# A change to a kernel

A Trainium2 kernel in raw Bass. Each change is traced through the code before it is run; then its result is given, and at the end why.

## The inputs

From the reference program:

~~~python
kernel_name = 'mk_seq_preln_d2_jaxref_r4_9938b0'
~~~

The reference program's inputs, by name, type and shape:

~~~text
L0_attn_x: float32 [4, 1024, 256]
L0_attn_W_qkv: float32 [256, 768]
L0_attn_W_out: float32 [256, 256]
L0_ffn_gate_w: float32 [256, 8]
L0_ffn_gate_b: float32 [8]
L0_ffn_rw1: float32 [8, 256, 512]
L0_ffn_rb1: float32 [8, 512]
L0_ffn_rw2: float32 [8, 256, 512]
L0_ffn_rb2: float32 [8, 512]
L0_ffn_rw3: float32 [8, 512, 256]
L0_ffn_rb3: float32 [8, 256]
L0_ffn_sw1: float32 [2, 256, 512]
L0_ffn_sb1: float32 [2, 512]
L0_ffn_sw2: float32 [2, 256, 512]
L0_ffn_sb2: float32 [2, 512]
L0_ffn_sw3: float32 [2, 512, 256]
L0_ffn_sb3: float32 [2, 256]
L1_attn_wq: float32 [256, 256]
L1_attn_bq: float32 [256]
L1_attn_wk: float32 [256, 256]
L1_attn_bk: float32 [256]
L1_attn_wv: float32 [256, 256]
L1_attn_bv: float32 [256]
L1_attn_wo: float32 [256, 256]
L1_attn_bo: float32 [256]
L1_attn_gamma: float32 [256]
L1_attn_beta: float32 [256]
L1_ffn_gate_w: float32 [256, 8]
L1_ffn_experts: float32 [8, 256, 256]
~~~

## The kernel

This version passes the check below. Parts that the changes do not touch are left out, as marked.

~~~python
import concourse.bass as bass
from concourse import mybir
from contextlib import ExitStack, contextmanager
F32 = mybir.dt.float32
F32R = mybir.dt.float32r
BF16 = mybir.dt.bfloat16
F16 = mybir.dt.float16
U32 = mybir.dt.uint32
I32 = mybir.dt.int32
ALU = mybir.AluOpType
ACT = mybir.ActivationFunctionType
AX = mybir.AxisListType
P = 128
B, S, D = 4, 1024, 256
N = B * S
T = N // P
TB = S // P
KD = D // P
# ... lines 19 to 22 left out
ONE = 1
# ... lines 24 to 28 left out
        self.ctx, self.ins = ctx, ins
    def pool_dma(self, count):
        taken, self.unused = self.unused[:count], self.unused[count:]
        return taken
class Chain:
    def __init__(self, eng, sem):
        self.eng, self.sem, self.count = eng, sem, ONE
# ... lines 36 to 40 left out
def phase(nc):
    sems = []
    with ExitStack() as e:
        def semaphore(name):
            sem = e.enter_context(nc.semaphore(name))
            sems.append(sem)
            return sem
        def begin():
            def start(eng, share):
                for sem in share:
                    eng.sem_clear(sem)
                for sem in share:
                    eng.sem_inc(sem, ONE)
            with nc.Block() as block:
                @block.sync
                def _(sp):
                    start(sp, sems[0::4])
                @block.scalar
                def _(act):
                    start(act, sems[1::4])
                @block.vector
                def _(dve):
                    start(dve, sems[2::4])
                @block.gpsimd
                def _(pool):
                    start(pool, sems[3::4])
            return e.enter_context(nc.Block())
        yield e, semaphore, begin
def setup(nc, g):
    c = g.ctx
    sb = lambda name, shape, dt=F32: c.enter_context(nc.sbuf_tensor(name, shape, dt))
# ... lines 72 to 75 left out
    g.ident = sb("ident", [P, P])
    g.unused = [c.enter_context(nc.semaphore(f"pool_dma{n}")) for n in range(24)]
    g.bank2 = [c.enter_context(nc.psum_tensor(f"banks{i}", [P, 1024], F32)) for i in range(4)]
    g.bank = [g.bank2[i // 2][:, 512 * (i % 2):512 * (i % 2 + 1)] for i in range(8)]
# ... lines 80 to 83 left out
        self.step, self.var_ready, self.std_ready, self.rstd_ready = [sem(n) for n in (
            "stat_step", "var_ready", "std_ready", "rstd_ready")]
# ... lines 86 to 89 left out
        at = ONE + 4 * n
# ... lines 91 to 113 left out
def window_attention(nc, g):
# ... lines 115 to 117 left out
    NU = NH // HU
    R = P // HU
    W2 = 2 * WIN
    Q = P // 2
    QB = P // R
    HO = NU // 2
    with phase(nc) as (e, semaphore, begin):
        sb = lambda n, shape, dt=F32: e.enter_context(nc.sbuf_tensor(f"wa_{n}", shape, dt))
        sem = lambda n: semaphore(f"wa_{n}")
# ... lines 127 to 152 left out
        w_in, const = sem("w_in"), sem("const")
# ... lines 154 to 160 left out
        s_done, max_ready, ex_ready, prob_ready, probT_done, probT_ready, out_done = [sem(n) for n in (
            "s_done", "max_ready", "ex_ready", "prob_ready", "probT_done", "probT_ready", "out_done")]
        oT_ready, rsum_ready, onT_ready, on_ready, y_done, x_ready, stats_ready = [sem(n) for n in (
            "oT_ready", "rsum_ready", "onT_ready", "on_ready", "y_done", "x_ready", "stats_ready")]
        b_s, b_pt, b_o, b_m = [g.bank[2 * n:2 * n + 2] for n in range(4)]
        block = begin()
        half = lambda n: slice(n * Q, (n + 1) * Q)
        @block.sync
        def _(sp):
            def load_x(b):
                src = g.ins["L0_attn_x"][b].rearrange("(t p) d -> p t d", p=P)
                sp.dma_start(g.x[:, b * TB:(b + 1) * TB, :], src).then_inc(x_in[b], 16)
            load_x(0)
            sp.dma_start(wqkv[:], g.ins["L0_attn_W_qkv"].rearrange("(k p) n -> p k n", p=P)).then_inc(wqkv_in, 16)
            for b in range(1, B):
                load_x(b)
            wo_rows = g.ins["L0_attn_W_out"].rearrange("(k c m i d) n -> k i m d c n", k=KD, c=HO, i=HP, d=DH)
            for j in range(HU):
                for m in range(2):
                    at = R * j + DH * m
                    sp.dma_start(wo[at:at + DH], wo_rows[j // HP, j % HP, m]).then_inc(w_in, 16)
# ... lines 182 to 495 left out
            def transposes(r, c, u):
                n, k = UP * (2 * r + c) + u, u % 2
                pe.wait_ge(prob_ready, ONE + n + 1)
                if c > 0 or u >= 2:
                    pe.wait_ge(probT_ready, ONE + n - 1)
                for j in range(HU):
                    last = nc.tensor.transpose(b_pt[k][:, P * j:P * (j + 1)], prob[k][:, j, :], g.ident[:])
                last.then_inc(probT_done, 1)
# ... lines 504 to 534 left out
class SharedTiles:
    LOADS = 3 + 2 + 4
    def __init__(self, nc, g, e, project):
        _, _, H = g.ins["L0_ffn_sw1"].shape
        sb = lambda name, shape, dt=F32: e.enter_context(nc.sbuf_tensor(f"m0_{name}", shape, dt))
# ... lines 540 to 558 left out
def normalised_tiles(nc, g, gate, gate_b, logits, rows_out, xnT_out, shared):
    E = logits.shape[2]
    C, HALVES = 4, 2
    STEPS, TH = T // C, C // HALVES
    with phase(nc) as (e, semaphore, begin):
        sb = lambda n, shape, dt=F32: e.enter_context(nc.sbuf_tensor(f"np_{n}", shape, dt))
        sem = lambda n: semaphore(f"np_{n}")
# ... lines 566 to 578 left out
        block = begin()
        b_tp = [g.bank[2 * u:2 * u + 2] for u in range(2)]
        b_g, b_l = g.bank[4:6], g.bank[6:8]
        half = lambda h: slice(TH * P * h, TH * P * (h + 1))
        @block.sync
        def _(sp):
            sp.wait_ge(gate_zero, ONE + 2)
            sp.dma_start(gw[:, :, 0:E], gate.rearrange("(k p) e -> p k e", p=P)).then_inc(gate_in, 16)
            sp.dma_start(gb[0:E], gate_b.rearrange("(e o) -> e o", o=1)).then_inc(gate_in, 16)
            rows = rows_out.rearrange("(i c p) d -> i p c d", c=C, p=P)
            shared.load_weights(sp, g.ins, 0, shared_in)
            for i in range(STEPS):
                sp.wait_ge(xn_ready, ONE + C * (i + 1))
                sp.dma_start(rows[i], xn[i % 2][:]).then_inc(rows_kept[i % 2], 16)
                if i:
                    sp.wait_ge(lo_ready, ONE + HALVES * i)
                    sp.dma_start(xnT_out[i - 1], part_of(i - 1)[:].bitcast(F32)).then_inc(parts_kept, 16)
            sp.wait_ge(lo_ready, ONE + HALVES * STEPS)
            sp.dma_start(xnT_out[STEPS - 1], part_of(STEPS - 1)[:].bitcast(F32)).then_inc(parts_kept, 16)
            sp.wait_ge(shared_in, ONE + 16 * shared.LOADS)
# ... lines 599 to 649 left out
        def _(pool):
            nc.gpsimd.memset(gw[:], 0.0).then_inc(gate_zero, 1)
            nc.gpsimd.memset(gb[:], 0.0).then_inc(gate_zero, 1)
            for i in range(STEPS):
                for h in range(HALVES):
                    pool.wait_ge(xnT_ready, ONE + HALVES * i + h + 1)
                    nc.gpsimd.tensor_copy(part_of(i)[:, 0, :, half(h)], xnT[i % 2][:, :, half(h)]).then_inc(hi_ready, 1)
        @block.tensor
        def _(pe):
            def transposes(i):
                for h in range(HALVES):
                    if i >= 2:
                        pe.wait_ge(xnT_ready, ONE + HALVES * (i - 2) + h + 1)
                    for c in range(TH):
                        t = TH * h + c
                        pe.wait_ge(xn_ready, ONE + C * i + t + 1)
                        for k in range(KD):
                            at = P * (KD * c + k)
                            last = nc.tensor.transpose(b_tp[i % 2][h][:, at:at + P], xn[i % 2][:, t, P * k:P * (k + 1)], g.ident[:])
                    last.then_inc(xnT_done, 1)
# ... lines 670 to 691 left out
def shared_expert(nc, g, n, xnT_parts, shared, project, slot, route=None, weights=(), gather=None, weight=None):
    ins = g.ins
    SH, _, H = ins["L0_ffn_sw1"].shape
    KH, C = H // P, 512
    NC, TC = N // C, C // P
    SL = 2 * TC
    with phase(nc) as (e, semaphore, begin):
        sb = lambda name, shape, dt=F32: e.enter_context(nc.sbuf_tensor(f"sh{n}_{name}", shape, dt))
        sem = lambda name: semaphore(f"sh{n}_{name}")
# ... lines 701 to 711 left out
        routed_in, x_ready, stats_ready = sem("routed_in"), sem("x_ready"), sem("stats_ready")
        xnT_in = [sem(f"xnT_in{s}") for s in range(2)]
        bT_done, bT_ready, step, consts_set = [sem(a) for a in ("bT_done", "bT_ready", "step", "consts_set")]
        w_hi, w_ready = sem("w_hi"), sem("w_ready")
        p1_done, p2_done, silu_ready, glu_ready, hi_ready, lo_ready, y_done, y_added = [sem(a) for a in (
            "p1_done", "p2_done", "silu_ready", "glu_ready", "hi_ready", "lo_ready", "y_done", "y_added")]
        b_p1, b_p2, b_y2 = g.bank[0:2], g.bank[2:4], g.bank[4:6]
        b_y = [b_y2[q // 2][:, D * (q % 2):D * (q % 2 + 1)] for q in range(TC)]
# ... lines 720 to 722 left out
        if route is not None:
            logits, block_e, block_f, source = route
            E, NB = logits.shape[2], block_e.shape[1]
# ... lines 726 to 729 left out
            earlier, all_rows = sb("earlier", [P, P], BF16), sb("all_rows", [P, P], BF16)
# ... lines 731 to 739 left out
            token = sb("token", [P, T])
# ... lines 741 to 747 left out
        block = begin()
# ... lines 749 to 751 left out
        def _(sp):
            if route is not None:
                sp.wait_ge(shared.parts_kept, 16 * NC)
                for kept in shared.rows_kept:
                    sp.wait_ge(kept, 16 * NC // 2)
            else:
                sp.wait_ge(w_ready, ONE + 2)
                project.load(sp, ins, routed_in)
                sp.wait_ge(routed_in, ONE + 16 * project.LOADS)
            for tile, src in weights:
                sp.dma_start(tile, src).then_inc(routed_in, 16)
            sp.wait_ge(routed_in, ONE + 16 * len(weights))
# ... lines 764 to 791 left out
        def _(dve):
# ... lines 793 to 814 left out
            def added(c):
                for q in range(TC):
                    xt = g.x[:, bass.ds(c * TC + q, 1), :].rearrange("p o d -> p (o d)")
                    dve.wait_ge(y_done, ONE + c * TC + 2 * (q // 2) + 2)
                    nc.vector.scalar_tensor_tensor(xt, b_y[q], 1.0 / SH, xt, ALU.mult, ALU.add).then_inc(y_added, 1)
# ... lines 820 to 853 left out
            def weighed(k):
                along(nc.vector.tensor_tensor(pick[:], taken[k][:], p[:], ALU.mult))
                along(nc.vector.tensor_reduce(weight[k][:], pick[:], axis=AX.X, op=ALU.add))
# ... lines 857 to 914 left out
            def hot(i):
                k, t0 = i // (T // TG), TG * (i % (T // TG))
                if i >= HOT:
                    dve.wait_ge(inverse_done, ONE + i - HOT + 1)
                for a in range(TG):
                    t = t0 + a
                    nc.vector.tensor_scalar(pos_hot[:, i % HOT, a], positions[:], pos_f[k][:, t:t + 1], None, ALU.is_equal)
                    last = nc.vector.tensor_scalar(blk_hot[:, i % HOT, a], block_ids[:], blk_f[k][:, t:t + 1], token[:, t:t + 1],
                                                   ALU.is_equal, ALU.mult)
                last.then_inc(hot_ready, 1)
# ... lines 925 to 1038 left out
def routed_blocks(nc, g, rows, source, sorted_out, block_e, w1, w2, shared, xnT_parts):
    ins = g.ins
    E, _, H = ins["L0_ffn_rw1"].shape
    KH, NB = H // P, block_e.shape[1]
    PAIRS = NB // 2
    with phase(nc) as (e, semaphore, begin):
        sb = lambda n, shape, dt=F32: e.enter_context(nc.sbuf_tensor(f"rb_{n}", shape, dt))
        sem = lambda n: semaphore(f"rb_{n}")
# ... lines 1047 to 1056 left out
        w_in, b_in, b3_in, b_done, b_ready = [sem(n) for n in ("w_in", "b_in", "b3_in", "b_done", "b_ready")]
        shared_in = sem("shared_in")
        xb_in, kept = g.pool_dma(2), [sem(f"kept{s}") for s in range(2)]
# ... lines 1060 to 1062 left out
        silu_ready, glu_ready, y_done, y_ready = [sem(n) for n in ("silu_ready", "glu_ready", "y_done", "y_ready")]
        b_x, b_p1, b_p2, b_y, b_b = g.bank[0:5]
        block = begin()
        @block.sync
        def _(sp):
# ... lines 1068 to 1071 left out
            dst = sorted_out.rearrange("(j p) d -> j p d", p=P)
# ... lines 1073 to 1088 left out
        def _(pool):
            for j in range(NB):
                if j >= 2:
                    pool.wait_ge(xT_done, ONE + j - 1)
                nc.gpsimd.indirect_dma_start(out=xb[j % 2][:], out_offset=None, in_=rows,
                                             in_offset=bass.IndirectOffsetOnAxis(ap=source[:, j:j + 1], axis=0)
                                             ).then_inc(xb_in[j % 2], 16)
        @block.vector
        def _(dve):
            def expert(j):
# ... lines 1099 to 1135 left out
            def step(s, j, used):
# ... lines 1137 to 1151 left out
        def _(act):
            def expert(j):
# ... lines 1154 to 1172 left out
        def _(pe):
            def expert(j):
# ... lines 1175 to 1228 left out
def mixture0(nc, g, project):
    ins = g.ins
    E, _, H = ins["L0_ffn_rw1"].shape
    NB, NC = 2 * T + E - 1, N // 512
    dram = lambda n, shape: nc.dram_tensor(n, shape, F32, kind="Internal").ap()
    rows, sorted_out = dram("normalised_rows", [N, D]), dram("sorted_out", [NB * P, D])
    xnT_parts = dram("xnT_parts", [NC, P, 2, KD, N // NC])
    with ExitStack() as e:
        sb = lambda n, shape, dt=F32: e.enter_context(nc.sbuf_tensor(f"m0_{n}", shape, dt))
# ... lines 1238 to 1243 left out
        with nc.sbuf_tensor("m0_w1", [P, E, KD, H], F32) as w1, nc.sbuf_tensor("m0_w2", [P, E, KD, H], F32) as w2:
# ... lines 1245 to 1254 left out
BL = 32
HR = P // 2
ST = 3 * DH
NP = T // 2
SLOTS = 3
# ... lines 1260 to 1263 left out
        at = HR * h + DH * b
# ... lines 1265 to 1268 left out
        at = HR * h + DH * b
# ... lines 1270 to 1278 left out
        at = [W * n for n in range(4)] + [3 * W + 2 * KD, 3 * W + 2 * KD + QT * DH, 3 * W + 2 * KD + QT * DH + D]
# ... lines 1280 to 1293 left out
def project_groups(nc, g, project, parts, values, x_kept, qs, ks, v):
    ins = g.ins
    with phase(nc) as (e, semaphore, begin):
        sb = lambda n, shape, dt=F32: e.enter_context(nc.sbuf_tensor(f"pg_{n}", shape, dt))
        sem = lambda n: semaphore(f"pg_{n}")
# ... lines 1299 to 1310 left out
        b_t, b_q, b_k, b_v = [g.bank[2 * n:2 * n + 2] for n in range(4)]
        block = begin()
# ... lines 1313 to 1315 left out
        def _(sp):
# ... lines 1317 to 1322 left out
            def keep(r, s):
                i = 2 * r + s
                for n in range(2):
                    for part, (tile, ready) in enumerate(((hi, hi_ready), (lo, lo_ready))):
                        sp.wait_ge(ready, ONE + 4 * i + 2 * n + 2)
                        dst = parts[n][part].rearrange("i (m p) t -> i p m t", m=KD)
# ... lines 1329 to 1355 left out
        def _(pool):
# ... lines 1357 to 1369 left out
            for a in range(SLOTS):
                residual(2 * a)
                pool.wait_ge(xn_bo_ready, ONE + 4 * (2 * a + 1))
                for h in range(2):
                    rows = slice(HR * h + BL, HR * h + HR)
# ... lines 1375 to 1442 left out
            def transposes(r, s):
                i = 2 * r + s
                pe.wait_ge(xn_ready, ONE + 2 * i + 2)
                pe.wait_ge(xnT_ready, ONE + 2 * r)
                for h in range(2):
                    for k in range(KD):
                        last = nc.tensor.transpose(b_t[s][:, P * (KD * h + k):P * (KD * h + k + 1)],
                                                   xn[s][h][:, P * k:P * (k + 1)], g.ident[:])
                last.then_inc(xnT_done, 1)
# ... lines 1452 to 1484 left out
def group_attention(nc, g, parts, values, x_kept, qs, ks, v, gamma, beta, gw, gate):
    ins = g.ins
    HALF = L // 2
    HQ = QT // 2
# ... lines 1489 to 1494 left out
    RING = 3
# ... lines 1496 to 1511 left out
        pair, at = (s - LAG) // (2 * UB) - 1, (s - LAG) % (2 * UB)
# ... lines 1513 to 1526 left out
    with phase(nc) as (e, semaphore, begin):
        sb = lambda n, shape, dt=F32: e.enter_context(nc.sbuf_tensor(f"ga_{n}", shape, dt))
        sem = lambda n: semaphore(f"ga_{n}")
# ... lines 1530 to 1538 left out
        ends_in, scaled_ready, x_ready, beta_ready = [sem(n) for n in ("ends_in", "scaled_ready", "x_ready", "beta_ready")]
# ... lines 1540 to 1542 left out
        w_in, nmax_zero = sem("w_in"), sem("nmax_zero")
# ... lines 1544 to 1549 left out
        b_s, b_t, b_o = g.bank2[0:2], g.bank[4:4 + RING], g.bank[7]
        block = begin()
        loads = [(h, n, b) for h in range(2) for n in range(2) for b in range(3)] + [(h, 2, 0) for h in range(2)]
        def max_parts(b, h):
# ... lines 1554 to 1556 left out
            for n in range(2):
                dst = q_cols[at:at + 1, 2 * gp + n].rearrange("o (q j p) -> o q j p", q=HQ, p=BL)
# ... lines 1559 to 1606 left out
        def _(pool):
            for s in range(2):
                nc.gpsimd.memset(nmax[s][:].bitcast(F32), 0.0).then_inc(nmax_zero, 1)
            for b in range(BLOCKS):
                pool.wait_ge(rows_ready, ONE + b + 1)
                for dst, src in max_parts(b, 1):
                    nc.gpsimd.dma_start(dst, src).then_inc(max_in[1][b % 2], 16)
            pool.wait_ge(ends_in, ONE + 16 * 3)
            for i in range(READY // 4):
                pool.wait_ge(x_ready, ONE + 4 * i + 4)
                four = g.x[:, 4 * i:4 * i + 4, :]
                nc.gpsimd.tensor_tensor(four, four, beta[:].unsqueeze(1).broadcast_to([P, 4, D]), ALU.add).then_inc(beta_ready, 1)
        @block.vector
        def _(dve):
            dve.wait_ge(nmax_zero, ONE + 2)
            nc.vector.memset(closing.eps[:], LN_EPS)
            def new_x(i):
                for t in range(4 * i, 4 * i + 4):
                    nc.vector.scalar_tensor_tensor(g.x[:, t, :], g.x[:, t, :], g.mean[:, t:t + 1], gamma[:],
                                                   ALU.subtract, ALU.mult).then_inc(scaled_ready, 1)
                dve.wait_ge(xb_in[4 * i // QUARTER], ONE + 16)
                dve.wait_ge(scaled_ready, ONE + 4 * i + 4)
                for t in range(4 * i, 4 * i + 4):
                    nc.vector.scalar_tensor_tensor(g.x[:, t, :], g.x[:, t, :], g.rstd[:, t:t + 1], kept_tiles(qs, t, 1)[:, 0],
                                                   ALU.mult, ALU.add).then_inc(x_ready, 1)
# ... lines 1632 to 1635 left out
            for s in range(STEPS):
                for kind, arg in step_uses(s):
# ... lines 1638 to 1650 left out
                    elif kind == "context":
# ... lines 1652 to 1654 left out
                        nc.vector.tensor_tensor(ctxn[:].rearrange("p n q d -> p q n d"), src[:, :, :, 0:DH],
                                                rsum[:].unsqueeze(3).broadcast_to([P, QT, NG, DH]), ALU.mult).then_inc(use_read, 1)
# ... lines 1657 to 1677 left out
        def _(act):
            def weights(back, n):
# ... lines 1680 to 1684 left out
                nc.scalar.activation(probT[k % SETS][2 * h + n][:], b_t[ring_place["weights", w] % RING][:], ACT.Exp, scale=SCALE).then_inc(exp_ready, 1)
            def outputs(b):
# ... lines 1687 to 1689 left out
                nc.scalar.activation(o[b % 2][:], b_o[:], ACT.Copy).then_inc(o_ready, 1)
            def context_copy(m):
                act.wait_ge(cT_done, ONE + m + 1)
                for h in range(2):
                    src = b_t[ring_place["contextT", m] % RING][:, 2 * P * h:2 * P * (h + 1)].rearrange("p (n a t) -> p n a t", a=A, t=GT)
                    nc.scalar.activation(ctxT[:, h].rearrange("p a n t -> p n a t"), src, ACT.Copy).then_inc(ctxT_ready, 1)
# ... lines 1696 to 1707 left out
        def _(pe):
# ... lines 1709 to 1720 left out
            def scores(s, kh):
                c, h, n, q = score_unit(s)
                a, rows = c % SLOTS, slice(HR * h, HR * h + ST)
# ... lines 1724 to 1726 left out
            def scores_T(back, n):
# ... lines 1728 to 1730 left out
                rows = slice(HR * h, HR * h + ST + 1)
# ... lines 1732 to 1734 left out
                bank = ring_bank(ring_place["weights", w])
                nc.tensor.matmul(bank[:], ks[a][rows, 2 * gp + n, P * kt:P * (kt + 1)],
                                 qs[a][rows, 2 * gp + n, HALF * hf:HALF * (hf + 1)], start=True, stop=True).then_inc(sT_done, 1)
# ... lines 1738 to 1762 left out
            def context_T(m):
                bank = ring_bank(ring_place["contextT", m])
# ... lines 1765 to 1768 left out
            def project(m):
                slot = slot_of(use_place["project", m])
                pe.wait_ge(ctxT_ready, ONE + 2 * (m + 1))
                if m == 0:
                    pe.wait_ge(w_in, ONE + 16 * QT)
# ... lines 1774 to 1803 left out
def gated_tiles(nc, g, qs, gamma, beta, gw, logits, rows_out):
    E = logits.shape[2]
    C, HALVES = 4, 2
    STEPS, TH = T // C, C // HALVES
    with phase(nc) as (e, semaphore, begin):
        sb = lambda n, shape, dt=F32: e.enter_context(nc.sbuf_tensor(f"gt_{n}", shape, dt))
        sem = lambda n: semaphore(f"gt_{n}")
# ... lines 1811 to 1814 left out
        scaled_ready, x_ready, beta_ready, stats_ready = [sem(n) for n in ("scaled_ready", "x_ready", "beta_ready", "stats_ready")]
# ... lines 1816 to 1818 left out
        block = begin()
        b_tp = [g.bank[2 * u:2 * u + 2] for u in range(2)]
        b_g, b_l = g.bank[4:6], g.bank[6:8]
        half = lambda h: slice(TH * P * h, TH * P * (h + 1))
        @block.sync
        def _(sp):
            rows = rows_out.rearrange("(i c p) d -> i p c d", c=C, p=P)
            for i in range(STEPS):
                sp.wait_ge(xn_ready, ONE + C * (i + 1))
                sp.dma_start(rows[i], xn[i % 2][:]).then_inc(rows_kept[i % 2], 16)
            for u in range(2):
                sp.wait_ge(rows_kept[u], ONE + 16 * (STEPS // 2))
        @block.vector
        def _(dve):
            def normalise(i):
# ... lines 1834 to 1836 left out
                for c in range(C):
                    t = C * i + c
                    nc.vector.tensor_scalar(xn[i % 2][:, c, :], g.x[:, t, :], g.mean[:, t:t + 1], g.rstd[:, t:t + 1],
                                            ALU.subtract, ALU.mult).then_inc(xn_ready, 1)
            def last_tiles():
                tiles = range(READY, T)
                for t in tiles:
                    nc.vector.scalar_tensor_tensor(g.x[:, t, :], g.x[:, t, :], g.mean[:, t:t + 1], gamma[:],
                                                   ALU.subtract, ALU.mult).then_inc(scaled_ready, 1)
                dve.wait_ge(scaled_ready, ONE + LATE_TILES)
                for t in tiles:
                    nc.vector.scalar_tensor_tensor(g.x[:, t, :], g.x[:, t, :], g.rstd[:, t:t + 1], kept_tiles(qs, t, 1)[:, 0],
                                                   ALU.mult, ALU.add).then_inc(x_ready, 1)
                dve.wait_ge(x_ready, ONE + LATE_TILES)
# ... lines 1851 to 1867 left out
        def _(act):
            def transposed(i):
                for h in range(HALVES):
# ... lines 1871 to 1873 left out
                    dst = xnT[i % 2][:, :, half(h)].rearrange("p k (t q) -> p t k q", t=TH)
                    nc.scalar.activation(dst, b_tp[i % 2][h].rearrange("p (t k q) -> p t k q", t=TH, k=KD),
                                         ACT.Copy).then_inc(xnT_ready, 1)
            def gated(i):
# ... lines 1878 to 1880 left out
                nc.scalar.activation(lT[i % 2][:], b_g[i % 2][0:E, :], ACT.Copy).then_inc(lT_ready, 1)
            def kept(i):
                act.wait_ge(l_done, ONE + i + 1)
                nc.scalar.activation(logits[:, C * i:C * (i + 1), :], b_l[i % 2][:, 0:C * E].rearrange("p (c e) -> p c e", c=C),
                                     ACT.Copy).then_inc(l_ready, 1)
# ... lines 1886 to 1896 left out
        def _(pe):
            def transposes(i):
                for h in range(HALVES):
                    if i >= 2:
                        pe.wait_ge(xnT_ready, ONE + HALVES * (i - 2) + h + 1)
                    for c in range(TH):
                        t = TH * h + c
                        pe.wait_ge(xn_ready, ONE + C * i + t + 1)
                        for k in range(KD):
                            at = P * (KD * c + k)
                            last = nc.tensor.transpose(b_tp[i % 2][h][:, at:at + P], xn[i % 2][:, t, P * k:P * (k + 1)], g.ident[:])
                    last.then_inc(xnT_done, 1)
            def gates(i):
# ... lines 1910 to 1912 left out
                for k in range(KD):
                    last = nc.tensor.matmul(b_g[i % 2][0:E, :], gw[:, k, :], xnT[i % 2][:, k, :], start=(k == 0), stop=(k == KD - 1))
                last.then_inc(gate_done, 1)
            def turned(i):
# ... lines 1917 to 1919 left out
                for c in range(C):
                    last = nc.tensor.transpose(b_l[i % 2][:, E * c:E * (c + 1)], lT[i % 2][:, P * c:P * (c + 1)], g.ident[0:E, 0:E])
                last.then_inc(l_done, 1)
            for i in range(STEPS + 2):
                if i < STEPS:
                    transposes(i)
                if 1 <= i <= STEPS:
                    gates(i - 1)
                if i >= 2:
                    turned(i - 2)
def attention1(nc, g, project, gate, logits, rows):
    dram = lambda n, shape: nc.dram_tensor(n, shape, F32, kind="Internal").ap()
    parts = [[dram(f"{n}_{part}", [NP, D, 2 * P]) for part in ("rounded", "rest")] for n in ("queries", "keys")]
    values, x_kept = dram("values", [NP, P, NG * QT * BL]), dram("x_kept", [N, D])
    with ExitStack() as e:
        sb = lambda n, shape, dt=F32: e.enter_context(nc.sbuf_tensor(f"a1_{n}", shape, dt))
# ... lines 1936 to 1938 left out
        gw = sb("gw", [P, KD, logits.shape[2]])
        project_groups(nc, g, project, parts, values, x_kept, qs, ks, v)
        group_attention(nc, g, parts, values, x_kept, qs, ks, v, gamma, beta, gw, gate)
        gated_tiles(nc, g, qs, gamma, beta, gw, logits, rows)
SINKHORN_ITERS, CLIP = 8, 1e-6
def sinkhorn(nc, g, logits, gates):
    E = logits.shape[2]
    with phase(nc) as (e, semaphore, begin):
        sb = lambda n, shape, dt=F32: e.enter_context(nc.sbuf_tensor(f"sk_{n}", shape, dt))
        sem = lambda n: semaphore(f"sk_{n}")
        ones = sb("ones", [P, P])
        p = sb("p", [P, B, TB, E])
        token_sum, expert_sum = sb("token_sum", [P, B, E]), sb("expert_sum", [P, B, TB])
        ones_set, step, p_ready, sums_done = sem("ones_set"), sem("step"), sem("p_ready"), sem("sums_done")
        bank = g.bank[0]
        block = begin()
        @block.gpsimd
        def _(pool):
            nc.gpsimd.memset(ones[:], 1.0).then_inc(ones_set, 1)
        @block.tensor
        def _(pe):
            pe.wait_ge(ones_set, ONE + 1)
            for n in range(SINKHORN_ITERS):
                pe.wait_ge(p_ready, ONE + n + 1)
                nc.tensor.matmul(bank[:, 0:T * E], ones[:], p[:].rearrange("p b q e -> p (b q e)"),
                                 start=True, stop=True).then_inc(sums_done, 1)
        @block.vector
        def _(dve):
            link = Chain(dve, step)
            nc.vector.tensor_scalar(p[:].rearrange("p b q e -> p (b q) e"), logits[:], CLIP, None, ALU.max).then_inc(p_ready, 1)
            for n in range(SINKHORN_ITERS):
                dve.wait_ge(sums_done, ONE + n + 1)
                link(nc.vector.tensor_reduce(token_sum[:], bank[:, 0:T * E].rearrange("p (b q e) -> p b e q", b=B, q=TB),
                                             axis=AX.X, op=ALU.add))
                link(nc.vector.reciprocal(token_sum[:], token_sum[:]))
                link(nc.vector.tensor_tensor(p[:], p[:], token_sum[:].unsqueeze(2).broadcast_to([P, B, TB, E]), ALU.mult))
                link(nc.vector.tensor_reduce(expert_sum[:], p[:], axis=AX.X, op=ALU.add))
                link(nc.vector.reciprocal(expert_sum[:], expert_sum[:]))
                last = n == SINKHORN_ITERS - 1
# ... lines 1978 to 2030 stand in the diff
            dve.wait_ge(gT_done, ONE + 1)
            link(nc.vector.tensor_copy(left[0][:], b_g[0:BE, :]))
            for r in range(ROUNDS):
                eight = slice(8 * r, 8 * r + 8)
                link(nc.vector.max(out=top[:, eight], in_=left[r % 2][:]))
                link(nc.vector.max_index(out=top_at[:, eight], in_max=top[:, eight], in_values=left[r % 2][:]))
                if r < ROUNDS - 1:
                    link(nc.vector.match_replace(out=left[(r + 1) % 2][:], in_to_replace=top[:, eight],
# ... lines 2039 to 2191 stand in the diff
    project = ProjectTiles(nc, g)
    mixture0(nc, g, project)
    gate = g.ins["L1_ffn_gate_w"]
    rows = nc.dram_tensor("routed_rows", [N, D], F32, kind="Internal").ap()
    with nc.sbuf_tensor("gate_logits", [P, T, gate.shape[1]], F32) as logits:
        attention1(nc, g, project, gate, logits, rows)
        mixture1(nc, g, logits, rows, out)
_INS = ['L0_attn_x', 'L0_attn_W_qkv', 'L0_attn_W_out', 'L0_ffn_gate_w', 'L0_ffn_gate_b', 'L0_ffn_rw1', 'L0_ffn_rb1',
        'L0_ffn_rw2', 'L0_ffn_rb2', 'L0_ffn_rw3', 'L0_ffn_rb3', 'L0_ffn_sw1', 'L0_ffn_sb1', 'L0_ffn_sw2', 'L0_ffn_sb2',
        'L0_ffn_sw3', 'L0_ffn_sb3', 'L1_attn_wq', 'L1_attn_bq', 'L1_attn_wk', 'L1_attn_bk', 'L1_attn_wv', 'L1_attn_bv',
        'L1_attn_wo', 'L1_attn_bo', 'L1_attn_gamma', 'L1_attn_beta', 'L1_ffn_gate_w', 'L1_ffn_experts']
def kernel(**inputs):
    import numpy as _np
    import concourse.bacc as _bacc
    from concourse import mybir as _mybir
    from concourse.bass_utils import run_bass_kernel_spmd as _run
    nc = _bacc.Bacc("TRN2", target_bir_lowering=False, num_devices=1)
    arrays, aps = {}, {}
    for name in _INS:
        a = _np.ascontiguousarray(inputs[name])
        arrays[f"in_{name}_dram"] = a
        aps[name] = nc.dram_tensor(f"in_{name}_dram", a.shape, _mybir.dt.from_np(a.dtype), kind="ExternalInput").ap()
    out = nc.dram_tensor("out_0_dram", (B, S, D), F32, kind="ExternalOutput").ap()
    with ExitStack() as ctx:
        program(nc, Shared(ctx, aps), out)
    r = _run(nc, [arrays], core_ids=[0])
    return r.results[0]["out_0_dram"]
~~~

## The check

Each version is built for the chip and then run in the instruction-level simulator with its race detector on. The run must end, and the outputs must be finite and agree with the reference within bounds. A version can fail by a data race, a semaphore race, a deadlock, NaN or inf, wrong values, a read of memory that it has not written, or a refusal by the build. The simulator fills memory that was never written with NaN and refuses most reads of bytes that still belong to an earlier tile.

## Change 1, to the kernel above

~~~diff
--- before.py
+++ after.py
@@ -1978,53 +1978,139 @@
                 dst = gates[:].rearrange("p q b e -> p b q e") if last else p[:]
                 nc.vector.tensor_tensor(dst, p[:], expert_sum[:].unsqueeze(3).broadcast_to([P, B, TB, E]),
                                         ALU.mult).then_inc(p_ready, 1)
-def top_tokens(nc, g, gates, index, value, place):
+def routed_experts(nc, g, gates, rows, outputs, out):
     E = gates.shape[3]
     BE, M = B * E, S // E
     ROUNDS = M // 8
+    SL, YS, HOTS = 4, 3, 4
+    HB = B // 2
     with phase(nc) as (e, semaphore, begin):
-        sb = lambda n, shape, dt=F32: e.enter_context(nc.sbuf_tensor(f"tt_{n}", shape, dt))
-        sem = lambda n: semaphore(f"tt_{n}")
+        sb = lambda n, shape, dt=F32: e.enter_context(nc.sbuf_tensor(f"re_{n}", shape, dt))
+        sem = lambda n: semaphore(f"re_{n}")
         left = [sb(f"left{k}", [BE, S]) for k in range(2)]
         top, top_at = sb("top", [BE, M]), sb("top_at", [BE, M], U32)
         top_at_f = sb("top_at_f", [BE, M])
-        indexT = sb("indexT", [M, BE])
+        indexT, index, value = sb("indexT", [M, BE]), sb("index", [M, BE], U32), sb("value", [M, BE])
         batch_row = sb("batch_row", [M, B, E])
         token = sb("token", [M, S], F16)
         rank1 = sb("rank1", [M, 1], BF16)
         expert = sb("expert", [P, E])
-        is_token = [sb(f"is_token{k}", [M, S], BF16) for k in range(2)]
-        key = sb("key", [P, B, E, TB])
-        best, best_i = sb("best", [P, T]), sb("best_i", [P, T], I32)
-        best_e, best_r = sb("best_e", [P, T], I32), sb("best_r", [P, T], I32)
-        row, has = sb("row", [P, T]), sb("has", [P, T])
-        consts, gT_done, step, top_ready, topT_done, topT_ready = [sem(n) for n in (
-            "consts", "gT_done", "step", "top_ready", "topT_done", "topT_ready")]
-        is_ready, rank_done = sem("is_ready"), sem("rank_done")
-        b_g, b_t, b_r = g.bank2[0], g.bank[2], g.bank[3]
+        is_token = [sb(f"is_token{k}", [M, S], BF16) for k in range(HOTS)]
+        key = sb("key", [P, HB, E, TB])
+        best, best_i = sb("best", [P, HB * TB]), sb("best_i", [P, HB * TB], I32)
+        best_e, best_r = sb("best_e", [P, HB * TB], I32), sb("best_r", [P, HB * TB], I32)
+        row, has = sb("row", [P, HB * TB]), sb("has", [P, HB * TB])
+        place = sb("place", [P, T], U32)
+        w = sb("w", [P, E, KD, D])
+        taken = [sb(f"taken{s}", [M, D]) for s in range(SL)]
+        takenT = [sb(f"takenT{s}", [P, KD, M]) for s in range(SL)]
+        y = [sb(f"y{s}", [M, D]) for s in range(SL)]
+        got = [sb(f"got{s}", [P, D]) for s in range(SL)]
+        zero = sb("zero", [1, D])
+        consts, gT_done, step, top_ready, topT_done, index_ready = [sem(n) for n in (
+            "consts", "gT_done", "step", "top_ready", "topT_done", "index_ready")]
+        is_ready, rank_done, place_ready = sem("is_ready"), sem("rank_done"), sem("place_ready")
+        w_in, zero_set, zero_kept = sem("w_in"), sem("zero_set"), sem("zero_kept")
+        taken_in, got_in = g.pool_dma(SL), g.pool_dma(SL)
+        x_ready, out_done = sem("x_ready"), sem("out_done")
+        kept = [sem(f"kept{s}") for s in range(SL)]
+        t_done, t_ready, y_done, y_ready = [sem(n) for n in ("t_done", "t_ready", "y_done", "y_ready")]
+        b_g, b_top, b_r = g.bank2[0], g.bank[2], g.bank[3]
+        b_t = [g.bank[k] for k in (0, 1, 4, 5)]
+        b_y = [g.bank[k] for k in (6, 7, 2)]
         block = begin()
+        @block.sync
+        def _(sp):
+            sp.dma_start(w[:], g.ins["L1_ffn_experts"].rearrange("e (k p) n -> p e k n", p=P)).then_inc(w_in, 16)
+            sp.wait_ge(zero_set, ONE + 1)
+            for b in range(B):
+                sp.dma_start(outputs[b][S:S + 1, :], zero[:]).then_inc(zero_kept, 16)
+            for n in range(BE):
+                sp.wait_ge(y_ready, ONE + n + 1)
+                sp.dma_start(outputs[n // E][M * (n % E):M * (n % E + 1), :], y[n % SL][:]).then_inc(kept[n % SL], 16)
+            dst = out.rearrange("b (t p) d -> (b t) p d", p=P)
+            with sp.Fori(0, T) as t:
+                sp.wait_ge(x_ready, ONE + t + 1)
+                sp.dma_start(dst[bass.ds(t, 1), :, :].rearrange("t p d -> (t p) d"),
+                             g.x[:, bass.ds(t, 1), :].rearrange("p o d -> p (o d)")).then_inc(out_done, 16)
+            sp.wait_ge(out_done, ONE + 16 * T)
         @block.gpsimd
         def _(pool):
             io = dict(allow_small_or_imprecise_dtypes=True)
+            nc.gpsimd.memset(zero[:], 0.0).then_inc(zero_set, 1)
             nc.gpsimd.iota(token[:], pattern=[[1, S]], base=0, channel_multiplier=0, **io)
             nc.gpsimd.iota(rank1[:], pattern=[[0, 1]], base=1, channel_multiplier=1, **io)
             nc.gpsimd.iota(expert[:], pattern=[[1, E]], base=0, channel_multiplier=0, **io)
             nc.gpsimd.iota(batch_row[:], pattern=[[S, B], [0, E]], base=0, channel_multiplier=0, **io).then_inc(consts, 1)
+            pool.wait_ge(index_ready, ONE + 1)
+            for n in range(BE):
+                if n >= SL:
+                    pool.wait_ge(t_done, ONE + n - SL + 1)
+                nc.gpsimd.indirect_dma_start(out=taken[n % SL][:], out_offset=None, in_=rows,
+                                             in_offset=bass.IndirectOffsetOnAxis(ap=index[:, n:n + 1], axis=0)
+                                             ).then_inc(taken_in[n % SL], 16)
+            pool.wait_ge(zero_kept, ONE + 16 * B)
+            for t in range(T):
+                if t % TB == 0:
+                    for s in range(SL):
+                        pool.wait_ge(kept[s], ONE + 16 * (t // TB + 1) * (E // SL))
+                if t % (HB * TB) == 0:
+                    pool.wait_ge(place_ready, ONE + t // (HB * TB) + 1)
+                if t >= SL:
+                    pool.wait_ge(x_ready, ONE + t - SL + 1)
+                nc.gpsimd.indirect_dma_start(out=got[t % SL][:], out_offset=None, in_=outputs[t // TB],
+                                             in_offset=bass.IndirectOffsetOnAxis(ap=place[:, t:t + 1], axis=0)
+                                             ).then_inc(got_in[t % SL], 16)
         @block.tensor
         def _(pe):
+            def ranks(n):
+                pe.wait_ge(is_ready, ONE + n + 1)
+                for q in range(TB):
+                    last = nc.tensor.matmul(b_r[:, TB * n + q:TB * n + q + 1], is_token[n % HOTS][:, P * q:P * (q + 1)],
+                                            rank1[:], start=True, stop=True)
+                last.then_inc(rank_done, 1)
+            def transposes(n):
+                s = n % SL
+                pe.wait_ge(taken_in[s], 16 * (n // SL + 1))
+                if n >= SL:
+                    pe.wait_ge(t_ready, ONE + n - SL + 1)
+                for k in range(KD):
+                    last = nc.tensor.transpose(b_t[s][:, M * k:M * (k + 1)], taken[s][:, P * k:P * (k + 1)], g.ident[:])
+                last.then_inc(t_done, 1)
+            def products(n):
+                pe.wait_ge(t_ready, ONE + n + 1)
+                if n >= YS:
+                    pe.wait_ge(y_ready, ONE + n - YS + 1)
+                for k in range(KD):
+                    last = nc.tensor.matmul(b_y[n % YS][:, 0:D], takenT[n % SL][:, k, :], w[:, n % E, k, :],
+                                            start=(k == 0), stop=(k == KD - 1))
+                last.then_inc(y_done, 1)
             for q in range(TB):
                 last = nc.tensor.transpose(b_g[0:BE, P * q:P * (q + 1)], gates[:, q].rearrange("p b e -> p (b e)"), g.ident[:])
             last.then_inc(gT_done, 1)
             pe.wait_ge(top_ready, ONE + 1)
-            nc.tensor.transpose(b_t[:, 0:BE], top[:], g.ident[0:BE, 0:BE])
-            nc.tensor.transpose(b_t[:, BE:2 * BE], top_at_f[:], g.ident[0:BE, 0:BE]).then_inc(topT_done, 1)
+            nc.tensor.transpose(b_top[:, 0:BE], top[:], g.ident[0:BE, 0:BE])
+            nc.tensor.transpose(b_top[:, BE:2 * BE], top_at_f[:], g.ident[0:BE, 0:BE]).then_inc(topT_done, 1)
             pe.wait_ge(consts, ONE + 1)
+            pe.wait_ge(w_in, ONE + 16)
+            for n in range(LEAD):
+                ranks(n)
+            pe.wait_ge(index_ready, ONE + 1)
+            transposes(0)
             for n in range(BE):
-                pe.wait_ge(is_ready, ONE + n + 1)
-                for q in range(TB):
-                    last = nc.tensor.matmul(b_r[:, TB * n + q:TB * n + q + 1], is_token[n % 2][:, P * q:P * (q + 1)],
-                                            rank1[:], start=True, stop=True)
-                last.then_inc(rank_done, 1)
+                if n + 1 < BE:
+                    transposes(n + 1)
+                products(n)
+                for m in range(LEAD + 2 * n, min(LEAD + 2 * n + 2, BE)):
+                    ranks(m)
+        @block.scalar
+        def _(act):
+            for n in range(BE):
+                act.wait_ge(t_done, ONE + n + 1)
+                if n >= SL:
+                    act.wait_ge(y_done, ONE + n - SL + 1)
+                nc.scalar.activation(takenT[n % SL][:], b_t[n % SL][:, 0:KD * M].rearrange("p (k m) -> p k m", k=KD),
+                                     ACT.Copy).then_inc(t_ready, 1)
         @block.vector
         def _(dve):
             link = Chain(dve, step)
@@ -2039,153 +2125,59 @@
                                                  in_values=left[r % 2][:], imm_value=-1.0))
             nc.vector.tensor_copy(top_at_f[:], top_at[:]).then_inc(top_ready, 1)
             dve.wait_ge(topT_done, ONE + 1)
-            nc.vector.tensor_copy(value[:], b_t[:, 0:BE])
-            link(nc.vector.tensor_copy(indexT[:], b_t[:, BE:2 * BE]))
+            nc.vector.tensor_copy(value[:], b_top[:, 0:BE])
+            link(nc.vector.tensor_copy(indexT[:], b_top[:, BE:2 * BE]))
             dve.wait_ge(consts, ONE + 1)
-            nc.vector.tensor_tensor(index[:], indexT[:], batch_row[:].rearrange("p b e -> p (b e)"), ALU.add)
+            nc.vector.tensor_tensor(index[:], indexT[:], batch_row[:].rearrange("p b e -> p (b e)"), ALU.add).then_inc(index_ready, 1)
+            def hot(n):
+                if n >= HOTS:
+                    dve.wait_ge(rank_done, ONE + n - HOTS + 1)
+                nc.vector.tensor_scalar(is_token[n % HOTS][:], token[:], indexT[:, n:n + 1], None, ALU.is_equal).then_inc(is_ready, 1)
+            def weighed(n):
+                dve.wait_ge(y_done, ONE + n + 1)
+                if n >= SL:
+                    dve.wait_ge(kept[n % SL], ONE + 16 * (n // SL))
+                nc.vector.tensor_scalar(y[n % SL][:], b_y[n % YS][:, 0:D], value[:, n:n + 1], None, ALU.mult).then_inc(y_ready, 1)
+            def places(h):
+                dve.wait_ge(rank_done, ONE + HB * E * (h + 1))
+                ranks = b_r[:, HB * E * TB * h:HB * E * TB * (h + 1)]
+                link(nc.vector.tensor_scalar(key[:].rearrange("p b e q -> p (b e q)"), ranks, float(E), None, ALU.mult))
+                link(nc.vector.tensor_tensor(key[:], key[:], expert[:].unsqueeze(1).unsqueeze(3).broadcast_to([P, HB, E, TB]), ALU.add))
+                link(nc.vector.tensor_reduce(best[:].rearrange("p (b q) -> p b q", b=HB), key[:].rearrange("p b e q -> p b q e"),
+                                             axis=AX.X, op=ALU.max))
+                link(nc.vector.tensor_copy(best_i[:], best[:]))
+                link(nc.vector.tensor_scalar(best_e[:], best_i[:], E - 1, None, ALU.bitwise_and))
+                link(nc.vector.tensor_scalar(best_r[:], best_i[:], E.bit_length() - 1, None, ALU.logical_shift_right))
+                link(nc.vector.scalar_tensor_tensor(row[:], best_e[:], float(M), best_r[:], ALU.mult, ALU.add))
+                link(nc.vector.tensor_scalar(has[:], best_r[:], 0.0, None, ALU.is_gt))
+                link(nc.vector.scalar_tensor_tensor(row[:], row[:], float(-S - 1), has[:], ALU.add, ALU.mult))
+                nc.vector.tensor_scalar(place[:, HB * TB * h:HB * TB * (h + 1)], row[:], float(S), None, ALU.add).then_inc(place_ready, 1)
+            def added(t):
+                xt = g.x[:, t, :]
+                dve.wait_ge(got_in[t % SL], 16 * (t // SL) + 16)
+                nc.vector.tensor_tensor(xt, got[t % SL][:], xt, ALU.add).then_inc(x_ready, 1)
+            for n in range(LEAD):
+                hot(n)
             for n in range(BE):
-                if n >= 2:
-                    dve.wait_ge(rank_done, ONE + n - 1)
-                nc.vector.tensor_scalar(is_token[n % 2][:], token[:], indexT[:, n:n + 1], None, ALU.is_equal).then_inc(is_ready, 1)
-            dve.wait_ge(rank_done, ONE + BE)
-            link(nc.vector.tensor_scalar(key[:].rearrange("p b e q -> p (b e q)"), b_r[:, 0:BE * TB], float(E), None, ALU.mult))
-            link(nc.vector.tensor_tensor(key[:], key[:], expert[:].unsqueeze(1).unsqueeze(3).broadcast_to([P, B, E, TB]), ALU.add))
-            link(nc.vector.tensor_reduce(best[:].rearrange("p (b q) -> p b q", b=B), key[:].rearrange("p b e q -> p b q e"),
-                                         axis=AX.X, op=ALU.max))
-            link(nc.vector.tensor_copy(best_i[:], best[:]))
-            link(nc.vector.tensor_scalar(best_e[:], best_i[:], E - 1, None, ALU.bitwise_and))
-            link(nc.vector.tensor_scalar(best_r[:], best_i[:], E.bit_length() - 1, None, ALU.logical_shift_right))
-            link(nc.vector.scalar_tensor_tensor(row[:], best_e[:], float(M), best_r[:], ALU.mult, ALU.add))
-            link(nc.vector.tensor_scalar(has[:], best_r[:], 0.0, None, ALU.is_gt))
-            link(nc.vector.scalar_tensor_tensor(row[:], row[:], float(-S - 1), has[:], ALU.add, ALU.mult))
-            link(nc.vector.tensor_scalar(place[:], row[:], float(S), None, ALU.add))
-def routed_experts(nc, g, rows, outputs, index, value, place, out):
-    E = g.ins["L1_ffn_experts"].shape[0]
-    BE, M = B * E, S // E
-    SL = 4
-    with phase(nc) as (e, semaphore, begin):
-        sb = lambda n, shape, dt=F32: e.enter_context(nc.sbuf_tensor(f"re_{n}", shape, dt))
-        sem = lambda n: semaphore(f"re_{n}")
-        w = sb("w", [P, E, KD, D])
-        taken = [sb(f"taken{s}", [M, D]) for s in range(SL)]
-        takenT = [sb(f"takenT{s}", [P, KD, M]) for s in range(SL)]
-        y = [sb(f"y{s}", [M, D]) for s in range(SL)]
-        got = [sb(f"got{s}", [P, D]) for s in range(SL)]
-        zero = sb("zero", [1, D])
-        w_in, zero_set, zero_kept = sem("w_in"), sem("zero_set"), sem("zero_kept")
-        taken_in, got_in = g.pool_dma(SL), g.pool_dma(SL)
-        x_ready, out_done = sem("x_ready"), sem("out_done")
-        kept = [sem(f"kept{s}") for s in range(SL)]
-        t_done, t_ready, y_done, y_ready = [sem(n) for n in ("t_done", "t_ready", "y_done", "y_ready")]
-        b_t, b_y = g.bank[0:SL], g.bank[SL:2 * SL]
-        block = begin()
-        @block.sync
-        def _(sp):
-            sp.dma_start(w[:], g.ins["L1_ffn_experts"].rearrange("e (k p) n -> p e k n", p=P)).then_inc(w_in, 16)
-            sp.wait_ge(zero_set, ONE + 1)
-            for b in range(B):
-                sp.dma_start(outputs[b][S:S + 1, :], zero[:]).then_inc(zero_kept, 16)
-            for at in range(BE):
-                b, n = at // E, at % E
-                sp.wait_ge(y_ready, ONE + at + 1)
-                sp.dma_start(outputs[b][M * n:M * (n + 1), :], y[at % SL][:]).then_inc(kept[at % SL], 16)
-            dst = out.rearrange("b (t p) d -> (b t) p d", p=P)
-            with sp.Fori(0, T) as t:
-                sp.wait_ge(x_ready, ONE + t + 1)
-                sp.dma_start(dst[bass.ds(t, 1), :, :].rearrange("t p d -> (t p) d"),
-                             g.x[:, bass.ds(t, 1), :].rearrange("p o d -> p (o d)")).then_inc(out_done, 16)
-            sp.wait_ge(out_done, ONE + 16 * T)
-        @block.gpsimd
-        def _(pool):
-            nc.gpsimd.memset(zero[:], 0.0).then_inc(zero_set, 1)
-            for n in range(BE):
-                if n >= SL:
-                    pool.wait_ge(t_done, ONE + n - SL + 1)
-                nc.gpsimd.indirect_dma_start(out=taken[n % SL][:], out_offset=None, in_=rows,
-                                             in_offset=bass.IndirectOffsetOnAxis(ap=index[:, n:n + 1], axis=0)
-                                             ).then_inc(taken_in[n % SL], 16)
-            pool.wait_ge(zero_kept, ONE + 16 * B)
-            for t in range(T):
-                if t % TB == 0:
-                    for s in range(SL):
-                        pool.wait_ge(kept[s], ONE + 16 * (t // TB + 1) * (E // SL))
-                if t >= SL:
-                    pool.wait_ge(x_ready, ONE + t - SL + 1)
-                nc.gpsimd.indirect_dma_start(out=got[t % SL][:], out_offset=None, in_=outputs[t // TB],
-                                             in_offset=bass.IndirectOffsetOnAxis(ap=place[:, t:t + 1], axis=0)
-                                             ).then_inc(got_in[t % SL], 16)
-        @block.tensor
-        def _(pe):
-            def transposes(b, n):
-                s, at = n % SL, b * E + n
-                pe.wait_ge(taken_in[s], 16 * (E // SL) * b + 16 * (n // SL + 1))
-                if n >= SL:
-                    pe.wait_ge(t_ready, ONE + at - SL + 1)
-                else:
-                    pe.wait_ge(t_ready, ONE + b * E)
-                for k in range(KD):
-                    last = nc.tensor.transpose(b_t[s][:, M * k:M * (k + 1)], taken[s][:, P * k:P * (k + 1)], g.ident[:])
-                last.then_inc(t_done, 1)
-            def products(b, n):
-                s, at = n % SL, b * E + n
-                pe.wait_ge(t_ready, ONE + at + 1)
-                if n >= SL:
-                    pe.wait_ge(y_ready, ONE + at - SL + 1)
-                else:
-                    pe.wait_ge(y_ready, ONE + b * E)
-                for k in range(KD):
-                    last = nc.tensor.matmul(b_y[s][:, 0:D], takenT[s][:, k, :], w[:, n, k, :],
-                                            start=(k == 0), stop=(k == KD - 1))
-                last.then_inc(y_done, 1)
-            pe.wait_ge(w_in, ONE + 16)
-            transposes(0, 0)
-            with pe.Fori(0, B - 1) as b:
-                for n in range(E):
-                    transposes(b + (n + 1) // E, (n + 1) % E)
-                    products(b, n)
-            for n in range(E):
-                if n + 1 < E:
-                    transposes(B - 1, n + 1)
-                products(B - 1, n)
-        @block.scalar
-        def _(act):
-            with act.Fori(0, B) as b:
-                for n in range(E):
-                    s, at = n % SL, b * E + n
-                    act.wait_ge(t_done, ONE + at + 1)
-                    if n >= SL:
-                        act.wait_ge(y_done, ONE + at - SL + 1)
-                    else:
-                        act.wait_ge(y_done, ONE + b * E)
-                    nc.scalar.activation(takenT[s][:], b_t[s][:, 0:KD * M].rearrange("p (k m) -> p k m", k=KD),
-                                         ACT.Copy).then_inc(t_ready, 1)
-        @block.vector
-        def _(dve):
-            with dve.Fori(0, B) as b:
-                for n in range(E):
-                    s, at = n % SL, b * E + n
-                    dve.wait_ge(y_done, ONE + at + 1)
-                    if n >= SL:
-                        dve.wait_ge(kept[s], ONE + 16 * (E // SL) * b + 16 * (n // SL))
-                    else:
-                        dve.wait_ge(kept[s], ONE + 16 * (E // SL) * b)
-                    nc.vector.tensor_scalar(y[s][:], b_y[s][:, 0:D], value[:, bass.ds(at, 1)], None, ALU.mult).then_inc(y_ready, 1)
-            with dve.Fori(0, T // SL) as i:
-                for s in range(SL):
-                    xt = g.x[:, bass.ds(SL * i + s, 1), :].rearrange("p o d -> p (o d)")
-                    dve.wait_ge(got_in[s], 16 * i + 16)
-                    nc.vector.tensor_tensor(xt, got[s][:], xt, ALU.add).then_inc(x_ready, 1)
+                for m in range(LEAD + 2 * n, min(LEAD + 2 * n + 2, BE)):
+                    hot(m)
+                weighed(n)
+                for h in range(2):
+                    if n == PLACES_AT[h]:
+                        places(h)
+                if n >= ADDS_AT:
+                    added(n - ADDS_AT)
+            for t in range(BE - ADDS_AT, T):
+                added(t)
+LEAD, PLACES_AT, ADDS_AT = 2, (8, 16), 20
 def mixture1(nc, g, logits, rows, out):
     E = logits.shape[2]
-    BE, M = B * E, S // E
     outputs = [nc.dram_tensor(f"routed_outputs{b}", [S + 1, D], F32, kind="Internal").ap() for b in range(B)]
     with ExitStack() as e:
         sb = lambda n, shape, dt=F32: e.enter_context(nc.sbuf_tensor(f"m1_{n}", shape, dt))
         gates = sb("gates", [P, TB, B, E])
-        index, value, place = sb("index", [M, BE], U32), sb("value", [M, BE]), sb("place", [P, T], U32)
         sinkhorn(nc, g, logits, gates)
-        top_tokens(nc, g, gates, index, value, place)
-        routed_experts(nc, g, rows, outputs, index, value, place, out)
+        routed_experts(nc, g, gates, rows, outputs, out)
 def program(nc, g, out):
     setup(nc, g)
     window_attention(nc, g)
~~~

### Trace

1. The diff, hunk by hunk.
   - `top_tokens` merges into `routed_experts`, with prefix `re_`. `index`, `value`, `place`, `w`, `taken`, `takenT`, `y`, `got` and `zero` become tiles of this phase. `is_token` goes from 2 to 4 slots, and `key`, `best` and the like shrink to half size (HB = 2).
   - Banks: `b_g` 0-1, `b_top` 2, `b_r` 3, `b_t` = 0, 1, 4, 5, `b_y` = 6, 7, 2. New semaphores are `index_ready` and `place_ready`.
   - SP: the Python loop for `y` to `outputs`, with `kept[n % SL]`.
   - Pool: constants, then all 32 `taken` gathers, then all 32 `got` gathers, the latter also gated by `place_ready`.
   - PE: `ranks`, `transposes` and `products` interleaved. ACT: unrolled copies.
   - DVE: `hot`, `weighed`, `places(h)` and `added(t)` interleaved under `LEAD, PLACES_AT, ADDS_AT = 2, (8, 16), 20`.
   - `mixture1` drops the tiles that it passed.

2. Shapes. `taken` is [M, D] and is transposed against the 128x128 `g.ident[:]`, so M = 128, E = 8, BE = 32, T = 32, TB = 8. The ranks use 32·8 = 256 fp32 columns, half of bank 3. Each `b_t` or `b_y` use is 256 columns. The new tiles together add well under 64 KiB per partition, so space raises no question.

3. Bank reuse across the joins. `transposes(0)` overwrites bank 0, which DVE reads in `tensor_copy(left[0][:], b_g[0:BE, :])`. That read is linked and precedes `top_ready`, which PE has waited for. `products(2)` writes bank 2, which `value` and `indexT` read. PE passes `pe.wait_ge(index_ready, ONE + 1)` first, and that increment sits on a DVE instruction after both copies, with `indexT` linked. Closed.

4. Who writes `value` before `weighed(0)` reads it as a scalar operand? The copy carries no increment, and the Trainium skill warns that a Vector scalar read directly after its writer can be stale. Here the linked `indexT` copy and several more instructions lie between. The Vector queue is strict FIFO, so the chained wait on the later copy covers it. `index` is read by Pool after `pool.wait_ge(index_ready, ONE + 1)`. Closed.

5. `hot` against `ranks`. `hot(4)` needs `rank_done` 2, which is `ranks(0)`, issued before the main loop. In general DVE trip n needs `ranks(2n-1)`, which PE issues in trip n-2 after `products(n-2)`. That product needs `weighed(n-5)`. At n = 14 the last pair, 30 and 31, needs `ranks(27)` of PE trip 12. No cycle here.

6. The `y` ring. `products(3)` needs `y_ready` 2, which is `weighed(0)`. `weighed(4)` needs `kept[0]` at 17, the full first store. `weighed(8)` needs 33. The third store on a slot is issued only after that wait, so partial increments of a later DMA cannot satisfy Pool's `ONE + 16 * (t // TB + 1) * (E // SL)` = 33 for t = 0. Closed.

7. `places(0)` at n = 8 reads columns 0 to 127 of bank 3 after `rank_done` reaches 17, so `ranks(0..15)` are done. What else writes bank 3 then? DVE trip 8 has already issued `hot(18)` and `hot(19)`. PE, after `products(8)`, runs `ranks(18)` and `ranks(19)` into columns 144 to 159. DVE meanwhile does `weighed(8)` and then the `key` read. The bytes are disjoint, yet the bank and the quadrants are shared and no wait orders them. The Trainium skill says that a TensorE write and a VectorE read in one bank and quadrant at the same time collide even at disjoint columns. This hazard stays open and depends on timing: both follow `products(8)`, DVE with one extra instruction in front, PE with sixteen small matmuls. `places(1)` needs all 32 ranks and is clean.

8. `added` inside the main loop. In trip n = 20, DVE does `weighed(20)` and then `added(0)`, whose first line is `dve.wait_ge(got_in[t % SL], 16 * (t // SL) + 16)`, so `got_in[0]` ≥ 16. Only Pool's second loop, at t = 0, raises it. Can Pool get there? Its first loop must finish first, and its trips run `pool.wait_ge(t_done, ONE + n - SL + 1)`:
   - n = 4 needs 2 (one transpose set);
   - n = 29 needs 27 (sets 0 to 25);
   - n = 30 needs 28 (sets 0 to 26);
   - n = 31 needs 29 (sets 0 to 27).

9. How far can PE run while DVE is held at `added(0)`? DVE has completed `weighed(0..20)`, so `y_ready` is 1 + 21 = 22.
   - PE trip 23: `transposes(24)`, then `products(23)`, which waits for `ONE + 23 - 3 + 1` = 22. It passes.
   - PE trip 24: `transposes(25)` waits for `t_ready` 23, which is ACT copy 21, itself needing `y_done` 19; it passes, as gather 25 needed only `t_done` 23. Then `products(24)` waits for `y_ready` ≥ 23, that is, `weighed(21)`. It blocks.
   - `transposes(26)` stands in trip 25, behind that wait in PE's program order.
   So `t_done` stops at 1 + 26 = 27.

10. Does anything else release it? Pool passes n = 29 at 27 and stops at n = 30, which needs 28. The cycle is: DVE's `added(0)` waits for `got_in[0]`; Pool's gather t = 0 stands behind `taken` gather 30; that waits for `transposes(26)`; PE holds it behind `products(24)`; that waits for `weighed(21)`, which stands behind `added(0)` on DVE. ACT only copies for sets already transposed, and SP only stores y 0 to 20. Neither raises `t_done`, `y_ready` or `got_in`. The cycle holds whatever the timing, since each edge is program order on one engine or a wait with a single source.

11. Remaining places. `got` reuse waits for `x_ready`, `place_ready` for t = 0 and 16 comes from trips 8 and 16, and `zero_kept` needs all 64 increments. `place` and `outputs` are written before their gathers. The final loop, `range(BE - ADDS_AT, T)`, covers t = 12 to 31, so no token tile is missed.

12. Weighing. The bank sharing in `places(0)` is met earlier in time but rests on overlap, and its bytes are disjoint. The circular wait of steps 8 to 10 is met on every schedule, and the run cannot end. The forecast is a deadlock, with a bank conflict on bank 3 as the second candidate.

Verdict before the run: it deadlocks (chance of passing: 2 in 100).

### Result

The version failed with a data race.

~~~text
PsumBankConflict: PSUM bank conflict (core 0): DVE READ(banks1) and the earlier PE WRITE(banks1) both use PSUM bank 3, partitions 0-31, and nothing orders them: the earlier instruction is PE instruction #12025 and engine DVE is only synchronized with PE instructions through #12009.
Prior Instruction I-20597 :  PE Matmult out=[dt.float32@banks1_set+671:[[1024, 128], [1, 1]]] in=[dt.bfloat16@re_rank1_set:[[1, 128], [1, 1]], dt.bfloat16@re_is_token3_set+896:[[1024, 128], [1, 128]]] start_tensor_calc=True stop_tensor_calc=True tile_size=(128, 128) tile_position=(0, 0)  update:S[re_rank_done]++1
Current Instruction I-21146 : DVE TensorScalarPtr wait:S[re_rank_done]>=17 out=[dt.float32@re_key_set:[[128, 128], [1, 128]]] in=[dt.float32@banks1_set+512:[[1024, 128], [1, 128]], 8] op0=AluOpType.mult reverse0=False op1=AluOpType.bypass reverse1=False apply_transpose=False is_tensor_scalar_addr=False is_scalar_tensor_tensor=False is_tensor_tensor_scan=False negate_second_output=False  update:S[re_step]++1
~~~

## Trying a fix

Step 7: `ranks(19)`, offset 671, writes bank 3 beside `places(0)`'s read at wait 17; `places(h)` must await every rank `hot` has released. Steps 8 to 10's deadlock also stands: Pool needs `transposes(27)`, behind `products(25)`, hence `weighed(22)` must precede `added(0)`.

~~~diff
--- before.py
+++ after.py
@@ -2140,5 +2140,5 @@
                 nc.vector.tensor_scalar(y[n % SL][:], b_y[n % YS][:, 0:D], value[:, n:n + 1], None, ALU.mult).then_inc(y_ready, 1)
             def places(h):
-                dve.wait_ge(rank_done, ONE + HB * E * (h + 1))
+                dve.wait_ge(rank_done, ONE + min(LEAD + 2 * PLACES_AT[h] + 2, BE))
                 ranks = b_r[:, HB * E * TB * h:HB * E * TB * (h + 1)]
                 link(nc.vector.tensor_scalar(key[:].rearrange("p b e q -> p (b e q)"), ranks, float(E), None, ALU.mult))
@@ -2170,5 +2170,5 @@
             for t in range(BE - ADDS_AT, T):
                 added(t)
-LEAD, PLACES_AT, ADDS_AT = 2, (8, 16), 20
+LEAD, PLACES_AT, ADDS_AT = 2, (8, 16), 22
 def mixture1(nc, g, logits, rows, out):
     E = logits.shape[2]
~~~

`places(0)` now waits for 21, so ranks 0 to 19 are done, and `ranks(20)` needs `hot(20)`, issued after the read. PE supplies 21 without further DVE work. With `ADDS_AT` 22, `weighed(22)` releases `products(25)`, `transposes(27)` follows, and Pool reaches `got` gather 0. Tiles 0 to 9 and 10 to 31 remain covered. No space is added; the risk is a fault in left-out lines or one hidden so far. Chance of passing: 88 in 100.

The patched version passed the check.

The pass confirms that the two hunks together leave no reported race or deadlock; the patched version was not run on a chip. Neither hunk was tested alone, so the pass does not prove that the deadlock existed. The new wait cures the bank conflict. It gives up the overlap of the first `key` read with `ranks(18)` and `ranks(19)`, and `ADDS_AT` 22 leaves 10 tiles inside the loop, not 12.

## Why change 1 failed

The rule goes by bank and quadrant, not by bytes. The Trainium skill's PSUM page measured a collision of a TensorE write with a VectorE read at disjoint columns, so a chip is harmed whenever the two overlap; not run here.

Before the change, all the rank columns of bank 3 were read in one piece after `dve.wait_ge(rank_done, ONE + BE)`, with no PE writer left.

The trace in hindsight. Step 7 found the exact pair, but said that it "depends on timing", and step 12 ranked it second because it "rests on overlap". That assumed that the checker needs two accesses to coincide. The message's ground is that "nothing orders them", and this holds on every schedule: the highest rank wait up to that read is 17, and the `y_done` wait of `weighed(8)` reaches only `products(8)`, which PE issues before `ranks(18)` and `ranks(19)`.

The read stands in DVE trip 8, while the circular wait of steps 8 to 10 begins only in trip 20, so the conflict was reported first. The circular wait recounts correctly, but no run showed it.

To carry over. When a change starts reading part of a PSUM bank before its other writers have finished, check that the waits order the read with every access by another engine to that bank and quadrant, disjoint columns included. An unordered pair counts as certain for the race detector, so rank it against a later deadlock by program position.
